# A change to a kernel

A Trainium2 kernel in Tile. Each change is traced through the code before it is run; then its result is given, and at the end why.

## The inputs

The reference program's inputs, by name, type and shape:

~~~text
L0_attn_x: float32 [2, 1024, 256]
L0_attn_Wq: float32 [256, 256]
L0_attn_Wk: float32 [256, 256]
L0_attn_Wv: float32 [256, 256]
L0_attn_Wp: float32 [256, 256]
L0_attn_bp: float32 [256]
L0_ffn_W_fc: float32 [1024, 256]
L0_ffn_W_proj: float32 [256, 1024]
L1_attn_wq_a: float32 [192, 256]
L1_attn_q_a_ln_w: float32 [192]
L1_attn_wq_b: float32 [3072, 192]
L1_attn_wkv_a: float32 [128, 256]
L1_attn_kv_a_ln_w: float32 [64]
L1_attn_wkv_b: float32 [4096, 64]
L1_attn_wo: float32 [256, 2048]
L1_ffn_w1: float32 [704, 256]
L1_ffn_w2: float32 [704, 256]
L1_ffn_w3: float32 [256, 704]
~~~

## The kernel

This version passes the check below. Parts that the changes do not touch are left out, as marked.

~~~python
from contextlib import ExitStack
import concourse.bass as bass
import concourse.tile as tile
from concourse import mybir
from concourse._compat import with_exitstack
from concourse.masks import make_identity
F32 = mybir.dt.float32
BF16 = mybir.dt.bfloat16
AF = mybir.ActivationFunctionType
ALU = mybir.AluOpType
AX = mybir.AxisListType
P = 128
B, S, E = 2, 1024, 256
NT = B * S // P
TB = S // P
KC = E // P
SC = 512
H0, D0 = 16, 16
HID0 = 1024
NH, NOPE, ROPE, VH = 16, 128, 64, 128
LQ, LKV = 192, 64
# ... lines 22 to 24 left out
HC1 = 6
HID1P = HC1 * P
QK_SCALE = (NOPE + ROPE) ** -0.5
MASKED = -3.0e38
@with_exitstack
def two_layers(ctx: ExitStack, tc: tile.TileContext, a: dict, out: bass.AP):
    nc = tc.nc
    x_d = a["x"].rearrange("(n p) e -> p n e", p=P)
    out_d = out.rearrange("b (n p) e -> p (b n) e", p=P)
    const = ctx.enter_context(tc.tile_pool(name="const", bufs=1))
    small = ctx.enter_context(tc.tile_pool(name="small", bufs=8))
    main = ctx.enter_context(tc.tile_pool(name="main", bufs=1))
    x_sb = main.tile([P, NT, E], F32, tag="x", name="x_sb")
    for g in range(4):
# ... lines 39 to 52 stand in the diff
    for key, v in (("ln", 1e-5), ("rms0", 1.1920929e-07), ("rms1", 1e-6)):
        eps[key] = const.tile([P, 1], F32, tag=f"eps_{key}", name=f"eps_{key}")
        nc.gpsimd.memset(eps[key], v)
    turn = [0]
    def copy_out(dst, src, scale=None):
        turn[0] += 1
        if turn[0] % 2:
            if scale is None:
                nc.vector.tensor_copy(dst, src)
            else:
                nc.vector.tensor_scalar(dst, src, scale, None, ALU.mult)
        else:
            nc.scalar.activation(dst, src, AF.Copy, scale=1.0 if scale is None else scale)
    def layernorm_T(scratch, xnT, ps_bank):
        mv = scratch.tile([P, NT, 2], F32, tag="ln_mv", name="ln_mv")
        rstd = scratch.tile([P, NT], F32, tag="ln_rstd", name="ln_rstd")
        for g in range(4):
            for n in range(4 * g, 4 * g + 4):
                st = small.tile([P, 6], F32, tag="ln_st", name="ln_st")
                nc.vector.bn_stats(st, x_sb[:, n, :])
# ... lines 73 to 75 left out
            nc.vector.reciprocal(r, r)
            for n in range(4 * g, 4 * g + 4, 2):
                pt = ps_bank("t")
                for k in range(2):
                    xn = scratch.tile([P, E], F32, tag="xn", name="xn")
                    nc.vector.tensor_scalar(
                        xn, x_sb[:, n + k, :], mv[:, n + k, 0:1], rstd[:, n + k : n + k + 1],
                        ALU.subtract, ALU.mult,
                    )
                    for kc in range(KC):
                        nc.tensor.transpose(
                            pt[:, (2 * kc + k) * P : (2 * kc + k + 1) * P],
                            xn[:, kc * P : (kc + 1) * P], ident,
                        )
                copy_out(
                    xnT[:, :, n * P : (n + 2) * P], pt.rearrange("p (c t) -> p c t", c=KC)
                )
    with ExitStack() as scope:
        w0 = scope.enter_context(tc.tile_pool(name="w0", bufs=1))
# ... lines 95 to 109 stand in the diff
        wp = w0.tile([P, KC, E], F32, tag="wp", name="wp")
        nc.gpsimd.dma_start(wp, a["wp"])
        bp = w0.tile([P, E], F32, tag="bp", name="bp")
        nc.gpsimd.dma_start(bp, a["bp"])
        wfc = w0.tile([P, KC, HID0], F32, tag="wfc", name="wfc")
        nc.gpsimd.dma_start(wfc, a["wfc"])
        wpr = w0.tile([P, HID0 // P, E], F32, tag="wpr", name="wpr")
        nc.gpsimd.dma_start(wpr, a["wpr"])
        half1 = w0.tile([P, P], BF16, tag="half1", name="half1")
        nc.gpsimd.memset(half1, 0.0)
        nc.gpsimd.memset(half1[0:64, 0:64], 1.0)
        nc.gpsimd.memset(half1[64:128, 64:128], 1.0)
        stage = []
        for i in range(3):
            t = l0.tile([P, H0, GC], F32, tag=f"stage{i}", name=f"stage{i}")
            nc.gpsimd.memset(t, 0.0 if i == 0 else 1.0)
            stage.append(t)
        nmx = []
        for k in range(2):
            t = l0.tile([P, TB, P], F32, tag=f"nmx{k}", name=f"nmx{k}")
            nc.gpsimd.memset(t, 0.0)
            nmx.append(t)
        xnT = main.tile([P, KC, B * S], F32, tag="xnT", name="xnT0")
        layernorm_T(l0t, xnT, ps_bank)
        for n in range(NT):
# ... lines 135 to 167 stand in the diff
                for kc in range(KC):
                    nc.tensor.matmul(
# ... lines 170 to 181 stand in the diff
            got = []
            for i in (1, 0, 2):
                st = stage[i]
                src = rows[b, i].rearrange("(j d) t -> d j t", d=D0)
# ... lines 186 to 192 stand in the diff
                got.append(t)
            heads[g] = got
        def turn_values(g, half):
# ... lines 196 to 369 stand in the diff
                        start=(kc == 0), stop=(kc == KC - 1),
                    )
                r = l0t.tile([P, SC], F32, tag="relu", name="relu")
                nc.scalar.activation(r, ph, AF.Relu)
                nc.vector.tensor_tensor(hT[:, hc, :], r, r, ALU.mult)
                sq = l0t.tile([P, SC], F32, tag="sq", name="sq")
                nc.gpsimd.tensor_tensor(sq, hT[:, hc, :], hT[:, hc, :], ALU.mult)
                nc.tensor.matmul(
                    pm[0:1, :], ones[:, 0:1], sq, start=(hc == 0), stop=(hc == NH0 - 1)
# ... lines 379 to 385 stand in the diff
                    start=True, stop=True,
                )
            rn = l0t.tile([P, 4], F32, tag="rn", name="rn")
# ... lines 389 to 395 stand in the diff
                        start=(hc == 0), stop=(hc == NH0 - 1),
                    )
                xt = x_sb[:, 4 * n + t, :]
                nc.vector.scalar_tensor_tensor(
                    xt, po[:, :E], rn[:, t : t + 1], xt, ALU.mult, ALU.add
                )
    with ExitStack() as scope:
        l1 = scope.enter_context(tc.tile_pool(name="l1", bufs=1))
        phase = ExitStack()
        l1t = phase.enter_context(tc.tile_pool(name="l1t", bufs=2))
        big = phase.enter_context(tc.tile_pool(name="big", bufs=3))
        dram = scope.enter_context(tc.tile_pool(name="dram1", bufs=1, space=bass.MemoryType.DRAM))
        ps = phase.enter_context(tc.tile_pool(name="ps", bufs=2, space=bass.MemoryType.PSUM))
        def big_tile(shape, name):
            return big.tile(shape, F32, tag="big", name=name)
        def ps_wide():
            return ps.tile([P, 2 * SC], F32, tag="wide", name="ps_wide")
        def ps_bank(tag):
            return ps.tile([P, SC], F32, tag=tag, name=f"ps_{tag}")
        wa = l1t.tile([P, KC, LQ + LKV + ROPE], F32, tag="wa", name="wa", bufs=1)
        nc.sync.dma_start(wa, a["wa"])
        w1 = l1t.tile([P, KC, HID1P], F32, tag="w1", name="w1", bufs=1)
        nc.scalar.dma_start(w1, a["w1"])
        w2 = l1t.tile([P, KC, HID1P], F32, tag="w2", name="w2", bufs=1)
        nc.gpsimd.dma_start(w2, a["w2"])
        w3 = l1t.tile([P, HC1, E], F32, tag="w3", name="w3", bufs=1)
        nc.scalar.dma_start(w3, a["w3"])
        cosk = l1t.tile([P, TB, 32], F32, tag="cosk", name="cosk", bufs=1)
        nc.sync.dma_start(cosk, a["cosk"])
        sink = l1t.tile([P, TB, 32], F32, tag="sink", name="sink", bufs=1)
        nc.sync.dma_start(sink, a["sink"])
        lnq = l1t.tile([RC, 2], F32, tag="lnq", name="lnq", bufs=1)
        nc.sync.dma_start(lnq, a["lnq"])
        lnkv = l1t.tile([P, LKV], F32, tag="lnkv", name="lnkv", bufs=1)
# ... lines 430 to 441 stand in the diff
        ckv = l1t.tile([P, NT, LKV + ROPE], F32, tag="ckv", name="ckv", bufs=1)
        ssq = l1t.tile([P, NT], F32, tag="ssq", name="ssq", bufs=1)
        ssk = l1t.tile([P, NT], F32, tag="ssk", name="ssk", bufs=1)
        for n in range(NT):
            pa = ps_bank("o")
            for kc in range(KC):
                nc.tensor.matmul(
                    pa[:, : LQ + LKV + ROPE], xnT[:, kc, n * P : (n + 1) * P], wa[:, kc, :],
                    start=(kc == 0), stop=(kc == KC - 1),
                )
            nc.vector.tensor_copy(qa[:, n, :], pa[:, :LQ])
            nc.vector.tensor_copy(ckv[:, n, :], pa[:, LQ : LQ + LKV + ROPE])
            jq = l1t.tile([P, LQ], F32, tag="sg", name="jq")
            nc.scalar.activation(jq, pa[:, :LQ], AF.Square, accum_out=ssq[:, n : n + 1])
            jk = l1t.tile([P, LKV], F32, tag="sg", name="jk")
            nc.scalar.activation(jk, pa[:, LQ : LQ + LKV], AF.Square, accum_out=ssk[:, n : n + 1])
        for ss, width in ((ssq, LQ), (ssk, LKV)):
            nc.scalar.activation(ss, ss, AF.Sqrt, bias=eps["rms1"], scale=1.0 / width)
            nc.vector.reciprocal(ss, ss)
        nc.vector.tensor_scalar(ssq, ssq, QK_SCALE, None, ALU.mult)
        def ternary1(w, key):
            n = w.shape[1]
            tot = small.tile([P, 1], F32, tag="tot", name="tot")
            nc.vector.tensor_reduce(tot, w, AX.X, ALU.add, apply_absolute_value=True)
            pt = ps_bank("t")
            nc.tensor.matmul(pt[:, 0:1], ones, tot, start=True, stop=True)
            th = small.tile([P, 2], F32, tag="th", name="th")
            nc.vector.tensor_scalar(
                th[:, 0:1], pt[:, 0:1], 1.0 / (HID1 * E), 1e-8, ALU.mult, ALU.add
            )
            nc.vector.tensor_scalar(th[:, 1:2], th[:, 0:1], -0.5, None, ALU.mult)
            nc.vector.tensor_scalar(th[:, 0:1], th[:, 0:1], 0.5, None, ALU.mult)
            neg = big_tile([P, n], f"neg_{key}")
            nc.gpsimd.tensor_scalar(neg, w, th[:, 1:2], None, ALU.is_lt)
            nc.vector.scalar_tensor_tensor(w, w, th[:, 0:1], neg, ALU.is_gt, ALU.subtract)
# ... lines 477 to 479 left out
        x1 = dram.tile([B * S, E], F32, tag="x1", name="x1")
        x1_d = x1.rearrange("(n p) e -> p n e", p=P)
        for n in range(B * S // SC):
            hid = big_tile([P, HC1, SC], f"hid_{n}")
            for hc in range(HC1):
                pw = ps_wide()
                for i, w in enumerate((w1, w2)):
                    for kc in range(KC):
                        nc.tensor.matmul(
                            pw[:, i * SC : (i + 1) * SC], w[:, kc, hc * P : (hc + 1) * P],
                            xnT[:, kc, n * SC : (n + 1) * SC],
                            start=(kc == 0), stop=(kc == KC - 1),
                        )
                sg = l1t.tile([P, SC], F32, tag="sg", name="sg")
                nc.scalar.activation(sg, pw[:, :SC], AF.Sigmoid)
                nc.vector.tensor_tensor(hid[:, hc, :], sg, pw[:, SC:], ALU.mult)
            for t in range(4):
                po = ps_bank("o")
                for hc in range(HC1):
                    nc.tensor.matmul(
                        po[:, :E], hid[:, hc, t * P : (t + 1) * P], w3[:, hc, :],
                        start=(hc == 0), stop=(hc == HC1 - 1),
                    )
                xt = x_sb[:, 4 * n + t, :]
                nc.vector.tensor_tensor(xt, xt, po[:, :E], ALU.add)
            nc.sync.dma_start(x1_d[:, 4 * n : 4 * n + 4, :], x_sb[:, 4 * n : 4 * n + 4, :])
        qnT = main.tile([RC, 2, B * S], F32, tag="xnT", name="qnT")
        for n in range(NT):
            nc.gpsimd.tensor_scalar(qa[:, n, :], qa[:, n, :], ssq[:, n : n + 1], None, ALU.mult)
        for n in range(0, NT, 4):
            for c in range(2):
                pt = ps_bank("t")
                for k in range(4):
                    nc.tensor.transpose(
                        pt[:RC, k * P : (k + 1) * P], qa[:, n + k, c * RC : (c + 1) * RC], ident
                    )
                nc.vector.tensor_scalar(
                    qnT[:, c, n * P : (n + 4) * P], pt[:RC, :], lnq[:, c : c + 1], None, ALU.mult
                )
        kv = l1t.tile([P, NT, LKV], F32, tag="kv", name="kv", bufs=1)
        for n in range(NT):
            nc.vector.scalar_tensor_tensor(
                kv[:, n, :], ckv[:, n, 0:LKV], ssk[:, n : n + 1], lnkv, ALU.mult, ALU.mult
# ... lines 523 to 525 left out
        for b in range(B):
            n0, n1 = b * TB, (b + 1) * TB
            even, odd = pe[:, n0:n1, :, 0], pe[:, n0:n1, :, 1]
            r = [l1t.tile([P, TB, 32], F32, tag=f"rk{i}", name=f"rk{i}", bufs=1) for i in range(4)]
            nc.gpsimd.tensor_tensor(r[0], even, cosk, ALU.mult)
            nc.gpsimd.tensor_tensor(r[1], odd, sink, ALU.mult)
            nc.gpsimd.tensor_tensor(r[2], odd, cosk, ALU.mult)
            nc.gpsimd.tensor_tensor(r[3], even, sink, ALU.mult)
            nc.gpsimd.tensor_tensor(ckv[:, n0:n1, LKV : LKV + 32], r[0], r[1], ALU.subtract)
            nc.gpsimd.tensor_tensor(ckv[:, n0:n1, LKV + 32 :], r[2], r[3], ALU.add)
        kT = l1.tile([P, B * S], F32, tag="kT", name="kT")
        for n in range(0, NT, 4):
            pt = ps_bank("t")
# ... lines 539 to 550 left out
        for p in range(NPAIR):
            t = {}
            for key, shape in (
                ("wbn", [P, 2, LQ]), ("wka", [P, 2, LKV]), ("wva", [P, 2, LKV]), ("wo", [P, 2, E]),
            ):
                t[key] = l1t.tile(shape, F32, tag=key, name=key)
                nc.sync.dma_start(t[key], a[key][:, 2 * p : 2 * p + 2, :])
            pm = ps_bank("t")
            for c in range(2):
                for hh in range(2):
                    at = c * P + hh * LKV
                    nc.tensor.matmul(
                        pm[:RC, at : at + LKV], t["wbn"][:, hh, c * RC : (c + 1) * RC],
                        t["wka"][:, hh, :], start=True, stop=True,
                    )
            copy_out(wm[:, :, p, :], pm[:RC, : 2 * P].rearrange("p (c h) -> p c h", c=2))
            pv = ps_bank("t")
            for hh in range(2):
                nc.tensor.matmul(
                    pv[hh * LKV : (hh + 1) * LKV, :E], t["wva"][:, hh, :], t["wo"][:, hh, :],
                    start=True, stop=True,
                )
            copy_out(wvo[:, p, :], pv[:, :E])
        phase.close()
        att = scope.enter_context(tc.tile_pool(name="att1", bufs=2))
        ps = scope.enter_context(tc.tile_pool(name="ps1", bufs=2, space=bass.MemoryType.PSUM))
        NH2 = NH // 2
        QP = NPAIR // 2
        def bank(tag):
            return ps.tile([P, SC], F32, tag=tag, name=f"ps_{tag}")
        blocks = [(b, i) for b in range(B) for i in reversed(range(TB))]
        qc, xt_in = {}, {}
        def query_half(b, i, g):
            tok = slice((b * TB + i) * P, (b * TB + i + 1) * P)
            box = {}
            def begin():
                if g == 0:
                    qc[b, i] = att.tile([P, 2, 2, QP, P], F32, tag="qc", name="qc")
                    for key in ("cosq", "sinq"):
                        box[key] = att.tile([P, P], F32, tag=key, name=key)
                        nc.sync.dma_start(box[key], a[key][:, i * P : (i + 1) * P])
                    qc[b, i, "trig"] = box
                box.update(qc[b, i, "trig"])
            def project(key, w):
                def f(r):
                    if r == 0:
                        box[key] = bank("t")
                    for c in range(2):
                        nc.tensor.matmul(
                            box[key][:, r * P : (r + 1) * P], w[:, c, QP * g + r, :], qnT[:, c, tok],
                            start=(c == 0), stop=(c == 1),
                        )
                return [lambda r=r: f(r) for r in range(QP)]
            def rotate():
                pw = box["pe"]
                cos, sin = (box[k].unsqueeze(1).to_broadcast([P, QP, P]) for k in ("cosq", "sinq"))
                t1 = att.tile([P, QP, P], F32, tag="t1", name="t1", bufs=1)
                nc.vector.tensor_tensor(t1, cos, pw.rearrange("p (r t) -> p r t", t=P), ALU.mult)
                t2 = att.tile([P, QP, P], F32, tag="t2", name="t2", bufs=1)
                for lo, hi in ((0, 64), (64, 0)):
                    nc.scalar.copy(t2[lo : lo + 64].rearrange("p r t -> p (r t)"), pw[hi : hi + 64])
                nc.gpsimd.tensor_tensor(t2, t2, sin, ALU.mult)
                for hh in range(2):
                    for x in range(2):
                        at = 64 * x + 32 * hh
                        nc.gpsimd.tensor_tensor(
                            qc[b, i][64 + 32 * x : 96 + 32 * x, g, hh], t1[at : at + 32],
                            t2[at : at + 32], ALU.add,
                        )
            def latent():
                for hh in range(2):
                    nc.scalar.copy(
                        qc[b, i][0:64, g, hh].rearrange("p r t -> p (r t)"),
                        box["lat"][64 * hh : 64 * hh + 64],
                    )
            return begin, project("pe", wpe), rotate, project("lat", wm), latent
        class Step:
            pass
        def new_step(b, i, g):
            s = Step()
            s.b, s.i, s.g = b, i, g
            s.nsb = 4 * (i + 1)
            s.pT = att.tile([P, 4 * TB, NH2, 32], F32, tag="pT", name="pT")
            s.rsum = att.tile([P, NH2], F32, tag="rsum", name="rsum")
            return s
        def scores(s, h, n0):
            w = P * (s.i + 1)
            n1 = min(n0 + SC, w)
            if n0 == 0:
                s.p = att.tile([P, S], F32, tag="p", name="p", bufs=4)
                s.nmax = None
            sc = bank("s")
            nc.tensor.matmul(
                sc[:, : n1 - n0], qc[s.b, s.i][:, s.g, h // QP, h % QP, :],
# ... lines 645 to 651 stand in the diff
            )
            s.nmax = nmax
            if n1 == w:
                p, rsum = s.p, s.rsum[:, h : h + 1]
                nc.scalar.activation(
                    p[:, :w], p[:, :w], AF.Exp, bias=nmax, scale=-1.0, accum_out=rsum
                )
        def turn_over(s, h, p):
            nc.vector.transpose(s.pT[:, : s.nsb, h, :], p[:, : 32 * s.nsb])
        def inverse(s):
            rinv = att.tile([P, NH2], F32, tag="rinv", name="rinv")
            nc.vector.reciprocal(rinv, s.rsum)
            rb = att.tile([P, QP, 2, 64], F32, tag="rb", name="rb")
            nc.gpsimd.tensor_copy(
                rb, rinv.rearrange("p (h r) -> p r h", h=2).unsqueeze(3).to_broadcast([P, QP, 2, 64])
            )
            s.rb = rb
        def inverse_T(s):
            pr = bank("t")
            for r in range(QP):
                nc.tensor.transpose(
                    pr[:, r * P : (r + 1) * P], s.rb[:, r].rearrange("p h d -> p (h d)"), ident
                )
            s.rT = att.tile([P, SC], F32, tag="rT", name="rT")
            nc.scalar.copy(s.rT, pr)
        def product(s, sb):
            if sb == 0:
                s.o = ps.tile([P, 4, SC], F32, tag="o", name="ps_o", bufs=1)
            for hh in range(2):
                for c in range(4):
                    nc.tensor.matmul(
                        s.o[64 * hh : 64 * hh + 64, c, : QP * 32],
                        vrep[32 * c : 32 * c + 32, s.b * 32 + sb, :],
                        s.pT[32 * c : 32 * c + 32, sb, QP * hh : QP * hh + QP, :],
                        start=(sb == 0), stop=(sb == s.nsb - 1), tile_position=(32 * c, 64 * hh),
                    )
        def normalize(s):
            s.xT = att.tile([P, QP, P], F32, tag="xT", name="xT", bufs=3)
            nc.vector.tensor_tensor(
                s.xT.rearrange("p r (c y) -> p r c y", c=4),
                s.o[:, :, : QP * 32].rearrange("p c (r y) -> p r c y", r=QP),
                s.rT.rearrange("p (r c y) -> p r c y", r=QP, c=4), ALU.mult,
            )
        def output(s0, s1):
            n = s0.b * TB + s0.i
            box = {}
            def f(r):
                if r == 0:
                    box["o"] = bank("t")
                    box["x"] = att.tile([P, E], F32, tag="xin", name="xin")
                    nc.sync.dma_start(box["x"], x1_d[:, n, :])
                nc.tensor.matmul(
                    box["o"][:, :E], (s0, s1)[r // QP].xT[:, r % QP, :], wvo[:, r, :],
                    start=(r == 0), stop=(r == NPAIR - 1),
                )
            def done():
                nc.vector.tensor_tensor(box["x"], box["x"], box["o"][:, :E], ALU.add)
                nc.sync.dma_start(out_d[:, n, :], box["x"])
            return [lambda r=r: f(r) for r in range(NPAIR)], done
        with tc.manual_schedule():
            for g in range(2):
                begin, pe_, rot, lat, copy = query_half(*blocks[0], g)
# ... lines 714 to 719 left out
                copy()
            steps = [(b, i, g) for b, i in blocks for g in range(2)]
            lag = []
            prev, older = None, None
            for at in range(len(steps) + 2):
                s = new_step(*steps[at]) if at < len(steps) else None
                side = [[] for _ in range(NH2 + 1)]
                late = [[] for _ in range(NH2 + 1)]
                if s is not None and s.g == 0:
                    nxt = blocks[at // 2 + 1] if at // 2 + 1 < len(blocks) else None
                if prev is not None:
                    late[1].append(lambda: inverse(prev))
                if s is not None and nxt is not None:
                    begin, pe_, rot, lat, copy = query_half(*nxt, s.g)
                    side[0] += [begin] + pe_
                    late[1].append(rot)
                    side[2] += lat
                    late[3].append(copy)
                if older is not None and older.g == 1:
                    ops, done = output(oldest, older)
                    side[1] += ops
                    late[2].append(done)
                if prev is not None:
                    n = prev.nsb
                    for sb in range(n):
                        side[2 + 6 * sb // n].append(lambda sb=sb: product(prev, sb))
# ... lines 746 to 760 left out
def _layout(i):
# ... lines 762 to 766 left out
    for key in ("q", "k", "v"):
# ... lines 768 to 773 left out
    wb = i["L1_attn_wq_b"].reshape(NH, NOPE + ROPE, LQ)
# ... lines 775 to 784 left out
    for key in ("w1", "w2"):
# ... lines 786 to 813 left out
~~~

## The check

Each version is built for the chip and then run in the instruction-level simulator with its race detector on. The run must end, and the outputs must be finite and agree with the reference within bounds. A version can fail by a data race, a semaphore race, a deadlock, NaN or inf, wrong values, a read of memory that it has not written, or a refusal by the build. The simulator fills memory that was never written with NaN and refuses most reads of bytes that still belong to an earlier tile. Tile gives a tile its slot at its first write; tiles of one tag take their slots in the order in which the code first writes them, while other ready work may be reordered; a deadlock over slots is found when the kernel is built.

## Change 1, to the kernel above

~~~diff
--- before.py
+++ after.py
@@ -39,14 +39,14 @@
         nc.sync.dma_start(x_sb[:, 4 * g : 4 * g + 4, :], x_d[:, 4 * g : 4 * g + 4, :])
     ident = const.tile([P, P], F32, tag="ident", name="ident")
     make_identity(nc, ident)
-    ident_b = const.tile([P, P], BF16, tag="ident_b", name="ident_b")
-    make_identity(nc, ident_b)
-    mask_b = const.tile([P, P], BF16, tag="mask_b", name="mask_b")
-    nc.gpsimd.memset(mask_b, 0.0)
+    maskz = const.tile([P, SC], BF16, tag="maskz", name="maskz")
+    nc.gpsimd.memset(maskz, 0.0)
     nc.gpsimd.affine_select(
-        out=mask_b, in_=mask_b, compare_op=ALU.is_ge, fill=MASKED, base=0,
+        out=maskz[:, SC - P :], in_=maskz[:, SC - P :], compare_op=ALU.is_ge, fill=MASKED, base=0,
         pattern=[[-1, P]], channel_multiplier=1,
     )
+    zeros = const.tile([P, 1], BF16, tag="zeros", name="zeros")
+    nc.gpsimd.memset(zeros, 0.0)
     ones = const.tile([P, P], F32, tag="ones", name="ones")
     nc.gpsimd.memset(ones, 1.0)
     eps = {}
@@ -95,15 +95,15 @@
         ps0 = scope.enter_context(tc.tile_pool(name="ps0", bufs=1, space=bass.MemoryType.PSUM))
         phase = ExitStack()
         l0 = phase.enter_context(tc.tile_pool(name="l0", bufs=1))
-        l0t = phase.enter_context(tc.tile_pool(name="l0t", bufs=2))
-        att = phase.enter_context(tc.tile_pool(name="att0", bufs=3))
         dram = phase.enter_context(tc.tile_pool(name="dram0", bufs=1, space=bass.MemoryType.DRAM))
+        first = ExitStack()
+        l0t = first.enter_context(tc.tile_pool(name="l0a", bufs=2))
         NG = 4 * B
         GC = 4 * D0
         def ps_pair():
-            return ps0.tile([P, 2, SC], F32, tag="w", name="ps_w", bufs=3)
-        def ps_bank(tag):
-            return ps0.tile([P, SC], F32, tag=tag, name=f"ps_{tag}")
+            return ps0.tile([P, 2, SC], F32, tag="s", name="ps_s", bufs=2)
+        def ps_bank(_=None):
+            return ps0.tile([P, SC], F32, tag="m", name="ps_m", bufs=3)
         wqkv = l0.tile([P, 3, KC, E], F32, tag="wqkv", name="wqkv")
         for i, key in enumerate(("wq", "wk", "wv")):
             nc.scalar.dma_start(wqkv[:, i], a[key])
@@ -135,33 +135,27 @@
             nc.gpsimd.tensor_tensor(x_sb[:, n, :], x_sb[:, n, :], bp, ALU.add)
         def ternary(w):
             n = w.shape[1]
-            wb = l0t.tile([P, n], BF16, tag="q_wb", name="q_wb", bufs=1)
+            wb = l0t.tile([P, n], BF16, tag="q_wb", name="q_wb")
             nc.scalar.copy(wb, w)
-            ab = l0t.tile([P, n], BF16, tag="q_ab", name="q_ab", bufs=1)
+            ab = l0t.tile([P, n], BF16, tag="q_ab", name="q_ab")
             nc.scalar.activation(ab, wb, AF.Abs)
-            tot = ps_bank("t")
+            tot = ps_bank()
             nc.tensor.matmul(tot[:, :n], half1, ab, start=True, stop=True)
-            sc = l0t.tile([P, n], BF16, tag="q_sc", name="q_sc", bufs=1)
+            sc = l0t.tile([P, n], BF16, tag="q_sc", name="q_sc")
             nc.vector.tensor_scalar(sc, tot[:, :n], 1.0 / 64, 1e-8, ALU.mult, ALU.max)
-            th = l0t.tile([P, n], F32, tag="q_th", name="q_th", bufs=1)
+            th = l0t.tile([P, n], F32, tag="q_th", name="q_th")
             nc.gpsimd.tensor_scalar(th, sc, 0.5 + 1.0 / 512, None, ALU.mult)
-            pos = l0t.tile([P, n], F32, tag="q_pos", name="q_pos", bufs=1)
+            pos = l0t.tile([P, n], F32, tag="q_pos", name="q_pos")
             nc.vector.tensor_tensor(pos, wb, th, ALU.is_gt)
-            neg = l0t.tile([P, n], F32, tag="q_neg", name="q_neg", bufs=1)
+            neg = l0t.tile([P, n], F32, tag="q_neg", name="q_neg")
             nc.vector.scalar_tensor_tensor(neg, th, -1.0, wb, ALU.mult, ALU.is_gt)
             nc.gpsimd.tensor_tensor(pos, pos, neg, ALU.subtract)
             nc.gpsimd.tensor_tensor(pos, pos, sc, ALU.mult)
             nc.gpsimd.tensor_tensor(pos, pos, w, ALU.subtract)
             nc.gpsimd.tensor_tensor(w, w, pos, ALU.add)
-        quant = [lambda c=c, h=h: ternary(wfc[:, c, h * SC : (h + 1) * SC]) for c in range(KC) for h in range(2)]
-        quant += [
-            lambda c=c: ternary(wpr[:, 2 * c : 2 * c + 2, :].rearrange("p c e -> p (c e)"))
-            for c in range(4)
-        ]
-        proj, rows = {}, {}
+        rows = {}
         def project(b, i, m):
-            if m == 0:
-                proj[b, i] = l0.tile([P, 2, S], F32, tag=f"proj{i}", name=f"proj{i}_{b}")
+            proj = l0.tile([P, S], F32, tag="proj", name=f"proj{i}_{b}_{m}", bufs=3)
             pw = ps_pair()
             for n in range(2):
                 at = b * S + n * SC
@@ -170,12 +164,20 @@
                         pw[:, n, :], wqkv[:, i, kc, m * P : (m + 1) * P],
                         xnT[:, kc, at : at + SC], start=(kc == 0), stop=(kc == KC - 1),
                     )
-            copy_out(
-                proj[b, i][:, m, :], pw.rearrange("p n s -> p (n s)"), 0.25 if i == 0 else None
-            )
+            copy_out(proj, pw.rearrange("p n s -> p (n s)"), 0.25 if i == 0 else None)
             if m == 0:
                 rows[b, i] = dram.tile([2 * P, S], F32, tag=f"rows{b}{i}", name=f"rows{b}{i}")
-            nc.sync.dma_start(rows[b, i][m * P : (m + 1) * P, :], proj[b, i][:, m, :])
+            nc.sync.dma_start(rows[b, i][m * P : (m + 1) * P, :], proj)
+        for i in (1, 0, 2):
+            for m in range(2):
+                project(0, i, m)
+        for c in range(KC):
+            for h in range(2):
+                ternary(wfc[:, c, h * SC : (h + 1) * SC])
+        for c in range(4):
+            ternary(wpr[:, 2 * c : 2 * c + 2, :].rearrange("p c e -> p (c e)"))
+        first.close()
+        l0t = phase.enter_context(tc.tile_pool(name="l0t", bufs=2))
         heads, values = {}, {}
         def gather(g):
             b, h4 = divmod(g, 4)
@@ -186,7 +188,7 @@
                 for c in range(4):
                     at = 256 * c + GC * h4
                     nc.sync.dma_start(st[32 * c : 32 * c + D0], src[:, :, at : at + GC])
-                t = l0t.tile([P, S], F32, tag=f"head{i}", name=f"head{i}_{g}", bufs=1 if i == 2 else 2)
+                t = l0t.tile([P, S], F32, tag=f"head{i}", name=f"head{i}_{g}", bufs=2 if i == 2 else 3)
                 (nc.vector if g == 0 and i < 2 else nc.gpsimd).tensor_copy(
                     t.rearrange("p (t j) -> p t j", j=H0), st.rearrange("p j t -> p t j")
                 )
@@ -196,174 +198,186 @@
             if half == 0:
                 values[g] = l0t.tile([P, TB, P], F32, tag="v", name=f"v_{g}")
             vT = heads[g][2]
-            pt = ps_bank("t")
+            pt = ps_bank()
             for j in range(4):
                 nc.tensor.transpose(
                     pt[:, j * P : (j + 1) * P], vT[:, (4 * half + j) * P : (4 * half + j + 1) * P], ident
                 )
-            copy_out(
-                values[g][:, 4 * half : 4 * half + 4, :], pt.rearrange("p (j d) -> p j d", d=P)
+            nc.scalar.copy(
+                values[g][:, 4 * half : 4 * half + 4, :].rearrange("p j d -> p (j d)"), pt
             )
         def quad(t, c, rows=32):
             return t[32 * c : 32 * c + rows]
-        def maxima(g):
+        MAXIMA = [(3, 0), (2, 0), (1, 0), (0, 0)] + [(i, 0) for i in range(4, 8)] + [
+            (i, SC) for i in (7, 6, 5, 4)
+        ]
+        WEIGHTS = [(0, j) for j in range(4)] + [(1, j) for j in range(8)]
+        WIDTH = [512, 384, 256, 128] + [512] * 4 + [512, 384, 256, 128]
+        def maxima(g, n, pair):
+            i, k0 = MAXIMA[n]
+            w = WIDTH[n]
             k, q, _ = heads[g]
-            nm = nmx[g % 2]
-            nm2 = l0t.tile([P, TB // 2, 4], F32, tag="nm2", name="nm2")
-            def step(i, half):
-                n = min(i + 1 - 4 * half, 4) * P
-                diagonal = i < 4 * half + 4
-                for cc in range(2):
-                    w = ps_pair()
-                    for c in (2 * cc, 2 * cc + 1):
-                        nc.tensor.matmul(
-                            w[:, c % 2, :n], quad(q, c, D0)[:, i * P : (i + 1) * P],
-                            quad(k, c, D0)[:, half * SC : half * SC + n],
-                            start=True, stop=not diagonal, tile_position=(32 * c, 0),
+            tiles = []
+            for c in pair:
+                t = ps_bank()
+                nc.tensor.matmul(
+                    t[:, :w], quad(q, c, D0)[:, i * P : (i + 1) * P], quad(k, c, D0)[:, k0 : k0 + w],
+                    start=True, stop=True, tile_position=(32 * c, 0),
+                )
+                tiles.append(t)
+            def reduce():
+                for c, t in zip(pair, tiles):
+                    dst = nmx[g % 2][:, i, 32 * c + D0 : 32 * c + D0 + 1]
+                    if k0 + w == (i + 1) * P:
+                        junk = l0t.tile([P, SC], F32, tag="junk", name="junk")
+                        nc.vector.tensor_tensor_reduce(
+                            junk[:, :w], t[:, :w], maskz[:, SC - w :], -1.0, dst if k0 else 3.0e38,
+                            ALU.add, ALU.min, dst,
                         )
-                    if diagonal:
-                        for c in range(2):
-                            nc.tensor.matmul(
-                                w[:, c, n - P : n], ident_b, mask_b, start=False, stop=True
-                            )
-                    if i >= 4 and half == 1:
-                        dst = nm2[:, i - 4, 2 * cc : 2 * cc + 2]
                     else:
-                        dst = nm[:, i, :].rearrange("p (c r) -> p c r", c=4)[:, 2 * cc : 2 * cc + 2, D0]
-                    nc.vector.tensor_reduce(dst, w[:, :, :n], AX.X, ALU.max, negate=True)
-            def finish():
-                m = nm[:, 4:, :].rearrange("p i (c r) -> p i c r", c=4)[:, :, :, D0]
-                nc.vector.tensor_tensor(m, m, nm2, ALU.min)
-                w = ps_pair()
-                for i in range(TB):
-                    nc.tensor.transpose(w[:, i // 4, (i % 4) * P : (i % 4 + 1) * P], nm[:, i, :], ident)
-                nc.vector.tensor_tensor(q, q, w.rearrange("p n s -> p (n s)"), ALU.add)
-            steps = []
-            for i in range(TB):
-                for half in range(i // 4 + 1):
-                    steps.append((min(i + 1 - 4 * half, 4), lambda i=i, half=half: step(i, half)))
-            steps.append((3, finish))
-            return steps
-        ctx_n = {}
-        def weigh(g):
-            b, h4 = divmod(g, 4)
+                        nc.vector.tensor_reduce(dst, t[:, :w], AX.X, ALU.max, negate=True)
+            return reduce
+        def finish(g, half):
+            q = heads[g][1][:, half * SC : (half + 1) * SC]
+            pt = ps_bank()
+            for i in range(4):
+                nc.tensor.transpose(pt[:, i * P : (i + 1) * P], nmx[g % 2][:, 4 * half + i, :], ident)
+            nc.vector.tensor_tensor(q, q, pt, ALU.add)
+        held, box, ctx_n = {}, {}, {}
+        def scores(g, n, pair):
+            iq, j = WEIGHTS[n]
             k, q, _ = heads[g]
-            v = values[g]
-            if h4 == 0:
-                ctx_n[b] = l0.tile([P, TB, E], F32, tag=f"ctx_n{b}", name=f"ctx_n{b}")
-            held, steps, box = {}, [], {}
-            def scores(iq, j):
-                i0 = max(j, 4 * iq)
-                n = (4 * iq + 4 - i0) * P
-                p = att.tile([P, 4, SC], F32, tag="p", name="p")
-                for cc in range(2):
-                    w = ps_pair()
-                    for c in (2 * cc, 2 * cc + 1):
-                        nc.tensor.matmul(
-                            w[:, c % 2, :n], quad(k, c, D0 + 1)[:, j * P : (j + 1) * P],
-                            quad(q, c, D0 + 1)[:, i0 * P : i0 * P + n],
-                            start=True, stop=True, tile_position=(32 * c, 0),
-                        )
-                    nc.scalar.activation(p[:, 2 * cc : 2 * cc + 2, :n], w[:, :, :n], AF.Exp)
+            w = WIDTH[n]
+            at = (4 * iq + 4) * P - w
+            if (g, n) not in held:
+                held[g, n] = l0t.tile([P, 4, SC], F32, tag="p", name="p", bufs=4)
+            p = held[g, n]
+            t = ps_pair()
+            for c in pair:
+                nc.tensor.matmul(
+                    t[:, c % 2, :w], quad(k, c, D0 + 1)[:, j * P : (j + 1) * P],
+                    quad(q, c, D0 + 1)[:, at : at + w],
+                    start=True, stop=True, tile_position=(32 * c, 0),
+                )
+            def weights():
+                nc.scalar.activation(p[:, pair[0] : pair[0] + 2, :w], t[:, :, :w], AF.Exp)
                 if j >= 4 * iq:
                     nc.gpsimd.affine_select(
-                        out=p[:, :, :P], in_=p[:, :, :P], compare_op=ALU.is_ge, fill=0.0, base=0,
-                        pattern=[[0, 4], [1, P]], channel_multiplier=-1,
-                    )
-                held[iq, j] = p, n
-            def product(iq, j):
-                p, n = held.pop((iq, j))
-                if j == 0:
-                    box["o"] = ps_bank("o")
-                for c in range(4):
-                    nc.tensor.matmul(
-                        quad(box["o"], c)[:, SC - n :], v[:, j, 32 * c : 32 * c + 32], p[:, c, :n],
-                        start=(j == 0), stop=(j == 4 * iq + 3), tile_position=(0, 32 * c),
-                    )
-            def close(iq):
-                o = l0t.tile([P, SC], F32, tag="oT", name="oT")
-                copy_out(o, box["o"])
-                pt = ps_bank("t")
-                for i in range(4):
-                    nc.tensor.transpose(pt[:, i * P : (i + 1) * P], o[:, i * P : (i + 1) * P], ident)
-                got = pt.rearrange("p (i c r) -> p i c r", i=4, c=4)
-                rinv = l0t.tile([P, 4, 4], F32, tag="rinv0", name="rinv0")
-                nc.vector.reciprocal(rinv, got[:, :, :, D0])
-                to = ctx_n[b][:, 4 * iq : 4 * iq + 4, :].rearrange("p i (c h d) -> p i c h d", c=4, h=4)
-                nc.vector.tensor_tensor(
-                    to[:, :, :, h4, :], got[:, :, :, :D0],
-                    rinv.unsqueeze(3).to_broadcast([P, 4, 4, D0]), ALU.mult,
-                )
-            for iq in range(2):
-                for j in range(4 * iq + 4):
-                    steps.append((min(4 * iq + 4 - j, 4), lambda iq=iq, j=j: scores(iq, j)))
-                    if j:
-                        steps.append((min(4 * iq + 5 - j, 4), lambda iq=iq, j=j: product(iq, j - 1)))
-                steps.append((1, lambda iq=iq: product(iq, 4 * iq + 3)))
-                steps.append((2, lambda iq=iq: close(iq)))
-            return steps
+                        out=p[:, pair[0] : pair[0] + 2, :P], in_=p[:, pair[0] : pair[0] + 2, :P],
+                        compare_op=ALU.is_ge, fill=0.0, base=0,
+                        pattern=[[0, 2], [1, P]], channel_multiplier=-1,
+                    )
+            return weights
+        def product(g, n, part):
+            iq, j = WEIGHTS[n]
+            w = WIDTH[n]
+            cut = w // 2 if w > 256 and j else w
+            lo, hi = ((0, cut), (cut, w))[part]
+            if lo == hi:
+                return
+            p = held[g, n]
+            if j == 0 and part == 0:
+                box["o"] = ps0.tile([P, SC], F32, tag="o", name="ps_o")
+            for c in range(4):
+                nc.tensor.matmul(
+                    quad(box["o"], c)[:, SC - w + lo : SC - w + hi],
+                    values[g][:, j, 32 * c : 32 * c + 32], p[:, c, lo:hi],
+                    start=(j == 0), stop=(j == 4 * iq + 3), tile_position=(0, 32 * c),
+                )
+        def take(g, iq):
+            box["oT", g, iq] = l0t.tile([P, SC], F32, tag="oT", name="oT")
+            nc.scalar.copy(box["oT", g, iq], box["o"])
+        def close(g, iq):
+            b, h4 = divmod(g, 4)
+            if iq == 0 and h4 == 0:
+                ctx_n[b] = l0.tile([P, TB, E], F32, tag=f"ctx_n{b}", name=f"ctx_n{b}")
+            o = box.pop(("oT", g, iq))
+            pt = ps_bank()
+            for i in range(4):
+                nc.tensor.transpose(pt[:, i * P : (i + 1) * P], o[:, i * P : (i + 1) * P], ident)
+            got = pt.rearrange("p (i c r) -> p i c r", i=4, c=4)
+            rinv = l0t.tile([P, 4, 4], F32, tag="rinv0", name="rinv0")
+            nc.vector.reciprocal(rinv, got[:, :, :, D0])
+            to = ctx_n[b][:, 4 * iq : 4 * iq + 4, :].rearrange("p i (c h d) -> p i c h d", c=4, h=4)
+            nc.vector.tensor_tensor(
+                to[:, :, :, h4, :], got[:, :, :, :D0],
+                rinv.unsqueeze(3).to_broadcast([P, 4, 4, D0]), ALU.mult,
+            )
         def project_out(b, i):
-            pt = ps_bank("t")
+            pt = ps_bank()
             for m in range(2):
                 nc.tensor.transpose(
                     pt[:, m * P : (m + 1) * P], ctx_n[b][:, i, m * P : (m + 1) * P], ident
                 )
             ctxT = l0t.tile([P, 2, P], F32, tag="ctxT", name="ctxT")
-            copy_out(ctxT, pt[:, : 2 * P].rearrange("p (m t) -> p m t", m=2))
-            po = ps_bank("t")
-            for m in range(2):
-                nc.tensor.matmul(
-                    po[:, :E], ctxT[:, m, :], wp[:, m, :], start=(m == 0), stop=(m == 1)
-                )
-            xt = x_sb[:, b * TB + i, :]
-            nc.vector.tensor_tensor(xt, xt, po[:, :E], ALU.add)
-        def merge(*lists):
-            total = [sum(c for c, _ in l) for l in lists]
-            done, at = [0.0] * len(lists), [0] * len(lists)
-            while any(at[n] < len(l) for n, l in enumerate(lists)):
-                n = min(
-                    (n for n, l in enumerate(lists) if at[n] < len(l)),
-                    key=lambda n: done[n] / total[n],
-                )
-                cost, f = lists[n][at[n]]
-                done[n] += cost
-                at[n] += 1
-                f()
-        for i in (1, 0, 2):
-            for m in range(2):
-                project(0, i, m)
-        gather(0)
-        turn_values(0, 0)
-        turn_values(0, 1)
-        merge(maxima(0))
-        for g in range(NG):
-            lists = [weigh(g)]
-            side = []
-            if g == 3:
-                for i in (1, 0, 2):
-                    for m in range(2):
-                        project(1, i, m)
-            if g + 1 < NG:
-                gather(g + 1)
-                lists.append(maxima(g + 1))
-                side += [(1, lambda h=h: turn_values(g + 1, h)) for h in range(2)]
-            if g % 4 == 0 and g:
-                side += [(1, lambda i=i: project_out(g // 4 - 1, i)) for i in range(TB)]
-            if g < 4:
-                side += [(1, quant.pop(0)) for _ in range(2)]
-            if side:
-                lists.append(side)
-            merge(*lists)
-        for i in range(TB):
-            project_out(B - 1, i)
+            nc.scalar.copy(ctxT.rearrange("p m t -> p (m t)"), pt[:, : 2 * P])
+            def rest():
+                po = ps_bank()
+                for m in range(2):
+                    nc.tensor.matmul(
+                        po[:, :E], ctxT[:, m, :], wp[:, m, :], start=(m == 0), stop=(m == 1)
+                    )
+                xt = x_sb[:, b * TB + i, :]
+                nc.vector.tensor_tensor(xt, xt, po[:, :E], ALU.add)
+            return rest
+        with tc.manual_schedule():
+            gather(0)
+            gather(1)
+            rest = None
+            for g in range(-1, NG + 1):
+                for n in range(12 if g < NG else 2):
+                    this, nxt = 0 <= g < NG, g + 1 < NG
+                    todo = []
+                    for a_, b_ in (((0, 1), (2, 3)), ((2, 3), (0, 1))):
+                        after = []
+                        if nxt:
+                            after.append(maxima(g + 1, n, a_))
+                        if this:
+                            after.append(scores(g, n, b_))
+                        for f in after:
+                            f()
+                        k = 12 * g + n - 2
+                        if 0 <= k < 12 * NG:
+                            product(k // 12, k % 12, a_[0] // 2)
+                            if a_[0] and k % 12 in (3, 11):
+                                take(k // 12, (k % 12) // 8)
+                    if n == 0 and 0 <= g and g + 2 < NG:
+                        gather(g + 2)
+                    if g == -1 and n % 2 == 0:
+                        project(1, (1, 0, 2)[n // 4], n // 2 % 2)
+                    if nxt and n == 6:
+                        finish(g + 1, 0)
+                    if this and n == 1:
+                        finish(g, 1)
+                    if (nxt or g == -1) and n in (8, 10):
+                        turn_values(g + 1, (n - 8) // 2)
+                    if this and n == 6:
+                        close(g, 0)
+                    if n == 1 and g > 0:
+                        done = g - 1
+                    if n == 2 and 0 < g < NG:
+                        close(g - 1, 1)
+                    if rest is not None:
+                        rest()
+                        rest = None
+                    if 4 <= g < 8 and n in (4, 9):
+                        at = 2 * (g - 4) + (n == 9)
+                        rest = project_out(0, at)
+            close(NG - 1, 1)
+            for i in range(TB):
+                f = project_out(B - 1, i)
+                if rest is not None:
+                    rest()
+                rest = f
+            rest()
         phase.close()
         l0t = scope.enter_context(tc.tile_pool(name="ffn0", bufs=2))
         NH0 = HID0 // P
         for n in range(B * S // SC):
             hT = l0t.tile([P, NH0, SC], F32, tag="hT", name=f"hT_{n}")
-            pm = ps_bank("o")
+            pm = ps0.tile([P, SC], F32, tag="o", name="ps_o")
             for hc in range(NH0):
-                ph = ps_bank("t")
+                ph = ps_bank()
                 for kc in range(KC):
                     nc.tensor.matmul(
                         ph, wfc[:, kc, hc * P : (hc + 1) * P], xnT[:, kc, n * SC : (n + 1) * SC],
@@ -379,7 +393,7 @@
                 )
             row = l0t.tile([1, SC], F32, tag="row", name="row")
             nc.vector.tensor_copy(row, pm[0:1, :])
-            pr = ps_bank("t")
+            pr = ps_bank()
             for t in range(4):
                 nc.tensor.matmul(
                     pr[:, t : t + 1], row[:, t * P : (t + 1) * P], ones[0:1, 0:1],
@@ -389,7 +403,7 @@
             nc.scalar.activation(rn, pr[:, 0:4], AF.Sqrt, bias=eps["rms0"], scale=1.0 / HID0)
             nc.vector.reciprocal(rn, rn)
             for t in range(4):
-                po = ps_bank("o")
+                po = ps_pair()[:, 0, :]
                 for hc in range(NH0):
                     nc.tensor.matmul(
                         po[:, :E], hT[:, hc, t * P : (t + 1) * P], wpr[:, hc, :],
@@ -430,12 +444,6 @@
         nc.sync.dma_start(lnkv, a["lnkv"])
         wpe = l1.tile([RC, 2, NPAIR, P], F32, tag="wpe", name="wpe")
         nc.gpsimd.dma_start(wpe, a["wpe"])
-        maskz = l1.tile([P, S], BF16, tag="maskz", name="maskz")
-        nc.gpsimd.memset(maskz, 0.0)
-        nc.gpsimd.affine_select(
-            out=maskz[:, S - P :], in_=maskz[:, S - P :], compare_op=ALU.is_ge, fill=MASKED, base=0,
-            pattern=[[-1, P]], channel_multiplier=1,
-        )
         xnT = main.tile([P, KC, B * S], F32, tag="xnT", name="xnT1")
         layernorm_T(l1t, xnT, ps_bank)
         qa = l1t.tile([P, NT, LQ], F32, tag="qa", name="qa", bufs=1)
@@ -645,7 +653,7 @@
                 kT[:, s.b * S + n0 : s.b * S + n1], start=True, stop=True,
             )
             nmax = small.tile([P, 1], F32, tag="nmax", name="nmax")
-            mask = maskz[:, S - (n1 - n0) :] if n1 == w else maskz[:, : n1 - n0]
+            mask = maskz[:, SC - (n1 - n0) :] if n1 == w else zeros.to_broadcast([P, n1 - n0])
             nc.vector.tensor_tensor_reduce(
                 s.p[:, n0:n1], sc[:, : n1 - n0], mask, -1.0, 3.0e38 if n0 == 0 else s.nmax,
                 ALU.add, ALU.min, nmax,
~~~

### Trace

1. The hunks, in order.
   - Constants: `ident_b` and `mask_b` go. `maskz` [P,512] BF16 and `zeros` [P,1] BF16 enter `const`.
   - Pools: a short-lived `l0a` pool. PSUM tags become `s` (2 pairs), `m` (3 banks) and `o` (1).
   - `ternary`: two slots per scratch tag; it runs before attention. `project`: one [P,S] tile per call, tag `proj`, three slots.
   - Heads: q and k get 3 slots, v gets 2. `turn_values` copies on ScalarE.
   - `maxima`, `finish`, `scores`, `product`, `take`, `close`, `project_out` are rewritten and driven by a manual loop over g = -1..8.
   - FFN: `pm` takes `o`, `ph` takes `m`, `po` takes half an `s` pair.
   - Layer 1: its own `maskz` goes; the mask is a slice of the 512-wide `maskz` or a broadcast of `zeros`.

2. PSUM space: `s` is 2 x 2 = 4 banks, `m` 3, `o` 1, which totals 8 of 8. `layernorm_T` calls `ps_bank("t")`, and the new signature takes and ignores the argument.

3. SBUF in the attention phase, KiB per partition.
   - x_sb 16, xnT 16, w0 about 19.3, constants and small about 4.
   - l0: wqkv 6, stages 12, nmx 8, proj 12, ctx_n 16, so 54.
   - l0t: q and k 24, v 8, values 8, junk 4, p 32, oT 4, ctxT 2, so about 82.
   - The sum is near 192 against about 208. `l0a` closes before `l0t` opens, and it was opened last, so the stack order holds.

4. Do the tables agree? `WIDTH` is 512, 384, 256, 128, four times 512, 512, 384, 256, 128.
   - `MAXIMA` entry 0 is (3,0): 512 = 4·128, diagonal. Entry 3 is (0,0): 128. Entries 4 to 7 are i = 4..7 with k0 = 0: k0+w = 512, never (i+1)·128, so plain `tensor_reduce`. Entry 8 is (7,512): 1024 = 8·128; entry 11 is (4,512): 640 = 5·128.
   - `WEIGHTS` entry 1 is (0,1): at = 512-384 = 128. Entry 8 is (1,4): at = 512. Entry 11 is (1,7): at = 896. All agree.

5. Is the diagonal masked correctly? `maskz[:, SC - w :]` ends in the 128-column triangle; earlier columns are zero. The reduction forms min of -(score+mask) from 3.0e38, and each row keeps its own diagonal element. In the second half `dst` is both initial operand and result. Its value was written at n = 4..7 by `tensor_reduce` with `negate=True`, and the initial value must be taken before the accumulator output exists, so the minimum covers both halves.

6. Does `finish` reach q before the scores? `finish(g+1, 0)` runs at n = 6, after entries 0..3. Scores for g+1 with iq = 0 start one g later. `finish(g, 1)` runs at n = 1 of g, after entries 8..11 of the previous trip, while `scores` reads q columns 512 and up from n = 4. At g = -1, `maxima(0)` runs; at g = 0, n = 1 its second half closes. Other nmx columns stay at the initial zero, so the add changes only rows 32c+16. Meanwhile `maxima(g+1)` writes the other nmx parity.

7. Can `product` read an unfilled p? It handles k = 12g+n-2, whose two pairs were exponentiated two trips before. Slots: p for n+4 reuses p of n, last read at n+2. Four are enough.
   - Column split: w = 384, j = 1 gives (0,192) and (192,384), targets 128..320 and 320..512. For j = 0 cut = w, so part 0 starts all 512 columns once and part 1 returns. No second start clears a partial sum.
   - `take` comes after part 1 at k%12 = 3 and 11; the next `o` tile is first written at k%12 = 4 or 0. One bank suffices.

8. Bank conflicts between row tiles: the Trainium skill's PSUM page forbids writes of different row tiles into one bank at once. `maxima` gives each c its own `m` tile; `scores` puts c%2 in separate banks. Reuse waits for the reader. `product` uses four column tiles in disjoint quadrants of `o`, all rows at 0, which that page allows.

9. Could the manual order hang on a slot? Each maxima half takes two of three `m` tiles and its `reduce` is issued before the next half.
   - `finish`, `close` and `turn_values` each take one and read it in the same call. `rest` allocates `po` only when called; two `ctxT` slots cover one pending.
   - `gather(g+2)` at n = 0 of g replaces q and k of g-1, last read by `scores(g-1, 11)`, issued earlier. v replaces head2 of g, last read by `turn_values(g, 1)` at g-1, n = 10. values of g+1 at n = 8 replaces g-1, last read at n = 1.
   - No wait points at a later instruction.

10. First and last trips. At g = -1, even n gives `project(1, ...)` i = 1,1,0,0,2,2 with m = 0,1,0,1,0,1: all six, before `gather(4)` at g = 2. At g = 8, n = 0 and 1 give k = 94 and 95, `take(7,1)`, then `close(7,1)`. `close(3,1)` is at g = 4, n = 2; `project_out(0, 0)` at n = 4. The eight blocks run at g = 4..7, n = 4 and 9, and each `rest` runs on the next trip. `ctx_n[1]` is first written at g = 4, n = 6, under its own tag.

11. Weights and FFN: all eight `ternary` calls precede the FFN and touch wfc and wpr in full. xnT is not replaced before the FFN. `po` writes bank 0 of a pair and only that is read. `ps_pair()` has two slots, and `pm` is read into `row` before its successor.

12. Layer 1: n1-n0 is at most 512, so `SC - (n1 - n0)` is never negative. At w = 1024, n0 = 0 the zeros are broadcast; n0 = 512 uses the whole `maskz`. Both inputs are written in `const` and outlive the scope. One input is PSUM, one SBUF, legal for VectorE. Lines 22 to 24 and the other omitted lines are not shown; no printed line still names `ident_b`.

13. Engine legality: `scalar.copy` from PSUM, `affine_select` on GpSimd over SBUF p, and DVE reads of one PSUM input are all allowed; no GpSimd operand lies in PSUM.

14. Forecast: nothing traced fails. The riskiest access is the in-place `dst` of `tensor_tensor_reduce`, closed by the `tensor_reduce` four trips earlier that fills it. Next is the manual order around the three `m` banks, closed by the immediate `for f in after: f()`. A pass is expected, with some risk left in the build's treatment of the new forms.

Verdict before the run: it passes the check (chance of passing: 83 in 100).

### Result

The version passed the check. It also gave the right result on a Trainium2 chip.

## Why change 1 passed

A near version deadlocked:

~~~text
DeadlockException: Deadlock detected!
Tile head2_2_810 (needed by I-811, InstTensorCopy from kernel.py::192) is waiting for a slot of tag 'head2' of pool 'l0t' (bufs=1); all of that tag's slots are held by head2_1_519.
If the tiles on a line above must be live at the same time, raise bufs= for their tag or give some of them another tag.
  line 818, in kernel: with tile.TileContext(nc) as tc:
~~~

From that version to this one:

~~~diff
--- before.py
+++ after.py
@@ -189,5 +189,5 @@
                     at = 256 * c + GC * h4
                     nc.sync.dma_start(st[32 * c : 32 * c + D0], src[:, :, at : at + GC])
-                t = l0t.tile([P, S], F32, tag=f"head{i}", name=f"head{i}_{g}", bufs=1 if i == 2 else 3)
+                t = l0t.tile([P, S], F32, tag=f"head{i}", name=f"head{i}_{g}", bufs=2 if i == 2 else 3)
                 (nc.vector if g == 0 and i < 2 else nc.gpsimd).tensor_copy(
                     t.rearrange("p (t j) -> p t j", j=H0), st.rearrange("p j t -> p t j")
@@ -272,5 +272,5 @@
             iq, j = WEIGHTS[n]
             w = WIDTH[n]
-            cut = w // 2 if w > 256 else w
+            cut = w // 2 if w > 256 and j else w
             lo, hi = ((0, cut), (cut, w))[part]
             if lo == hi:
~~~

The tightest place is `gather(g + 2)` at n = 0 of g = 0 to 5, inside `tc.manual_schedule()`. Its `head2` copy runs on GpSimd. With two slots, head2 of g+2 takes the slot of head2 of g, whose last reader, `turn_values(g, 1)`, was issued at trip g-1, n = 10, so the copy waits only on earlier work.

The near version differs here by `bufs=1 if i == 2 else 3`. Its other difference, `cut` without `and j`, changes only how the matmuls of `product` split their columns and takes no slot, so it has no part in this message; it would have let a second `start` clear the bits of the first half's columns at j = 0, but the build stopped before any values were computed. Its message names head2_2 waiting while head2_1 holds the only slot. head2_1 is read by `turn_values(1, 0)` and `turn_values(1, 1)`, placed at g = 0, n = 8 and 10, after `gather(2)` at n = 0.

The likely rest of the cycle, read from the code: the blocked GpSimd copy stands ahead of the `affine_select` of `scores(0, 1, ...)`; `product` for that step, at n = 3, needs it; TensorE's later transposes in `turn_values(1, ...)` stand behind that product. At g = -1 no `scores` run, so head2_1 could wait for `turn_values(0, ...)` without closing a cycle, which fits the first stuck tile being head2_2.

The deciding rule, a slot's new writer must not wait for a reader that in turn depends on work queued behind that writer, comes from the code and the message. `bufs=2 if i == 2 else 3` satisfies it.

The trace in hindsight. The forecast was right. Step 9 decided it: "v replaces head2 of g, last read by `turn_values(g, 1)` at g-1, n = 10" is exactly what the second slot buys. It did not follow what one slot would do through GpSimd's `affine_select`.

Step 14 is false in "the `tensor_reduce` four trips earlier". Entries 4 to 7 handle i = 4..7 and entries 8 to 11 handle i = 7, 6, 5, 4, so the distances are 1, 3, 5 and 7 trips. The order still holds.

Step 5 rested on an assumption about when the in-place initial value is read. The build settles the doubt about the new forms.

To carry over. When a prefetch is moved ahead in a manually ordered loop, check for each tag it fills that the last reader of the slot it reuses is issued earlier, and what else queues behind the waiting copy on its engine.
